# A change to a kernel

A Trainium2 kernel in raw Bass. Each change is traced through the code before it is run; then its result is given, and at the end why.

## The inputs

From the reference program:

~~~python
kernel_name = 'mk_hybrid_d1_jaxref_r8_ae5fc3'
~~~

The reference program's inputs, by name, type and shape:

~~~text
L0_attn_a_x: float32 [1, 2048, 128]
L0_attn_a_hawk_norm_gamma: float32 [128]
L0_attn_a_input_w: float32 [256, 128]
L0_attn_a_conv_w: float32 [128, 1, 4]
L0_attn_a_conv_b: float32 [128]
L0_attn_a_gates_w: float32 [256, 128]
L0_attn_a_gates_b: float32 [256]
L0_attn_a_forget_base: float32 [128]
L0_attn_a_output_w: float32 [128, 128]
L0_attn_a_gmlp_norm_gamma: float32 [128]
L0_attn_a_grow_w: float32 [512, 128]
L0_attn_a_shrink_w: float32 [128, 256]
L0_attn_b_ln_w: float32 [128]
L0_attn_b_ln_b: float32 [128]
L0_attn_b_Wq: float32 [128, 1024]
L0_attn_b_Wkv: float32 [128, 2048]
L0_attn_b_q_gamma: float32 [16, 1, 64]
L0_attn_b_k_gamma: float32 [16, 1, 64]
L0_attn_b_Wo: float32 [1024, 128]
L0_ffn_Wqkv: float32 [6, 128, 3072]
L0_ffn_q_scale: float32 [6, 64]
L0_ffn_k_scale: float32 [6, 64]
L0_ffn_Wo: float32 [6, 1024, 128]
L0_ffn_ln_g: float32 [6, 128]
L0_ffn_ln_b: float32 [6, 128]
L0_ffn_W1: float32 [6, 128, 682]
L0_ffn_b1: float32 [6, 682]
L0_ffn_W2: float32 [6, 341, 128]
L0_ffn_b2: float32 [6, 128]
~~~

## The kernel

This version passes the check below. Parts that the changes do not touch are left out, as marked.

~~~python
from contextlib import ExitStack
import numpy as np
import concourse.bass as bass
from concourse import mybir
ALU = mybir.AluOpType
ACT = mybir.ActivationFunctionType
AX = mybir.AxisListType
F32 = mybir.dt.float32
F32R = mybir.dt.float32r
BF16 = mybir.dt.bfloat16
P = 128
T = 2048
NT = T // P
H = 16
DH = 64
HP = H // 2
INNER = H * DH
WIN = 32
# ... lines 19 to 21 left out
GW = GT * P
NG = T // GW
FF = 341
FCH = [(0, 128), (128, 128), (256, 85)]
NEG = -1e30
class Signal:
    def __init__(self, sem, per_group, early=0):
        self.sem, self.per_group, self.early = sem, per_group, early
    def start(self, eng, nth):
        n = self.per_group - (self.early if nth else 0)
        if n:
            eng.sem_inc(self.sem, n)
    def wait(self, eng, turn, n):
        count = turn * self.per_group + (self.per_group + n + 1)
        if not isinstance(count, int) or count > 0:
            eng.wait_ge(self.sem, count)
class Settle:
    def __init__(self, sem):
        self.sem = sem
# ... lines 41 to 43 left out
    def __init__(self, sem):
        self.sem, self.n = sem, 0
# ... lines 46 to 48 left out
    def wait(self, eng):
        eng.wait_ge(self.sem, self.n)
def build_program(nc, d, out):
    ctx = ExitStack()
    with ctx:
        semaphores = {}
        def sem(name):
            if name not in semaphores:
                semaphores[name] = ctx.enter_context(nc.semaphore(name))
            return semaphores[name]
        stack_chain = Chain(sem("f_dve"))
        half_set = sem("half_set")
        settle = Settle(sem("settled"))
        def keep(name, shape, dt=F32):
            return ctx.enter_context(nc.sbuf_tensor(name, shape, dt))
        ps = ctx.enter_context(nc.psum_tensor("ps", [P, 8, 512], F32))
        xtok = keep("xtok", [P, NT, P])
        ident = keep("ident", [P, P])
# ... lines 67 to 120 left out
def layernorm_vector(v, chain, variance_ready, rstd_ready, src, dst, square, small, nth=1, eps=1e-5):
    mean, var, rstd = small[:, 0, 0:NT], small[:, 1, 0:NT], small[:, 2, 0:NT]
    chain.add(v.tensor_reduce(mean, src, axis=AX.X, op=ALU.add))
# ... lines 124 to 130 left out
    chain.add(v.tensor_reduce(var, square, axis=AX.X, op=ALU.add))
# ... lines 132 to 141 left out
    for b, bank in enumerate(banks):
# ... lines 143 to 148 left out
        def sb(name, shape, dt=F32):
            return mem.enter_context(nc.sbuf_tensor("a_" + name, shape, dt))
# ... lines 151 to 153 left out
        square = sb("square", [P, NT, P])
# ... lines 155 to 167 left out
        cols = sb("cols", [P, 16])
# ... lines 169 to 182 left out
    zpad, h_done, y_ps, y_sb, back_used = (sem(f"a_{n}") for n in ("zpad", "h", "y_ps", "y_sb", "back"))
# ... lines 184 to 188 left out
        for dst, src in ((w_in[:], d["input_wT"]), (w_gates[:], d["gates_wT"]), (w_out[:], d["output_wT"]),
                         (w_grow[:], d["grow_wT"]),
                         (w_shrink[:], d["shrink_wT"].rearrange("(c p) n -> p c n", p=P)),
                         (cw[:], d["conv_w"]), (G1, n(d["hawk_gamma"])), (G2, n(d["gmlp_gamma"])),
                         (CB, n(d["conv_b"])), (FB, n(d["forget_base"])),
                         (BF, n(d["gates_b"][0:P])), (BI, n(d["gates_b"][P:2 * P]))):
# ... lines 195 to 335 left out
        for m, dst, bias in ((0, forget, BF), (1, insig, BI)):
# ... lines 337 to 371 left out
    def halves(what, j, ahead=0):
# ... lines 373 to 375 left out
        n, ahead = (j + 1) % GT, (j + 1) // GT
# ... lines 377 to 387 left out
def at(index):
    return slice(index, index + 1) if isinstance(index, int) else bass.ds(index, 1)
def build_window_stack(nc, nth, chain, settle, ps, xtok, ident, identb, minus_half, small, d, sem, add_phase,
# ... lines 391 to 394 left out
        def sb(name, shape, dt=F32):
            return mem.enter_context(nc.sbuf_tensor(f"f{nth}_" + name, shape, dt))
        hT = sb("hT", [P, T])
        wqkv = sb("wqkv", [P, 3 * INNER])
        wo = sb("wo", [P, HP, P])
# ... lines 400 to 413 left out
        qk = [[sb(f"qk{i}{u}", [P, H, DH]) for u in range(2)] for i in range(2)]
# ... lines 415 to 418 left out
        pr = [sb(f"pr{i}", [P, H, 2 * WIN]) for i in range(2)]
        mx = sb("mx", [P, H])
        rs = [sb(f"rs{i}", [P, H]) for i in range(2)]
        pT = sb("pT", [P, HP, P])
        cn = sb("cn", [P, INNER])
        cT = sb("cT", [P, HP, P])
# ... lines 425 to 439 left out
    s_ps = signal("s_ps", GT, 1)
    pT_ps = signal("pT_ps", 2 * GT)
    ctx_ps = signal("ctx_ps", GT)
    cT_ps = signal("cT_ps", 2 * GT)
    o_ps = signal("o_ps", GT)
    ln_ps, xn_ps, ff_ps, y_ps = signal("ln_ps", 1), signal("xn_ps", 1), signal("ff_ps", 3), signal("y_ps", 1)
    squared = signal("squared", 2 * GT, 5)
    v_sb = signal("v_sb", GT, 2)
    qkT_sb = signal("qkT_sb", 4 * GT, 6)
    exp_sb = signal("exp_sb", GT, 1)
# ... lines 450 to 455 left out
    sums = signal("sums", 2 * GT, 5)
# ... lines 457 to 459 left out
    summed = signal("summed", GT, 1)
# ... lines 461 to 466 left out
    clamped, rinv = signal("clamped", 2 * GT, 5), signal("rinv", 2 * GT, 5)
# ... lines 468 to 470 left out
    consts = sem(f"f_consts")
# ... lines 472 to 504 left out
        what, j, ahead = order[i - step]
# ... lines 506 to 511 left out
        for dst, src in ((tabs[:], d["tabs"]), (mask32[:], d["masks"]), (decay[:], d["decay"])):
# ... lines 513 to 522 left out
        for half in range(2):
# ... lines 524 to 561 left out
        for h2 in range(2):
# ... lines 563 to 615 left out
        dst = wide_slot((what, j))
        for half in range(2):
# ... lines 618 to 627 left out
        for half in range(2):
# ... lines 629 to 637 left out
        dst = wide_slot(("s", j))
        qkT_sb.wait(pe, turn, 4 * j + 3)
        k_prev.wait(pe, turn, j)
        for half in range(2):
# ... lines 642 to 652 left out
    def transpose_probabilities(pe, turn, j):
        exp_sb.wait(pe, turn, j)
        for half in range(2):
            use = ("pT", 2 * j + half)
            wait_room(pe, turn, use)
            for c in range(4):
                hp = 4 * half + c
                src = pr[j % 2][:, 2 * hp:2 * hp + 2, :].rearrange("p a b -> p (a b)")
                last = pe.transpose(narrow_bank(use)[:, c * P:(c + 1) * P], src, ident[:])
            last.then_inc(pT_ps.sem, 1)
    def attend(pe, turn, j):
        wait_room(pe, turn, ("ctx", j))
        dst = wide_slot(("ctx", j))
        v_keys_wait(pe, turn, j)
        for hp in range(HP):
# ... lines 668 to 677 left out
        for half in range(2):
# ... lines 679 to 684 left out
    def project_out(pe, turn, j):
        wait_room(pe, turn, ("o", j))
        for hp in range(HP):
            if hp % 4 == 0:
                cT_sb.wait(pe, turn, 2 * j + hp // 4)
            last = pe.matmul(narrow_bank(("o", j))[:, 0:P], wo[:, hp, :], cT[:, hp, :],
                             start=(hp == 0), stop=(hp == HP - 1))
        last.then_inc(o_ps.sem, 1)
    def tensor_turn(pe, turn, layer, g):
# ... lines 694 to 697 left out
        for j in range(1, GT):
            n, projected = (j + 1) % GT, turn + (j + 1) // GT
# ... lines 700 to 738 left out
        for c, (o, m) in enumerate(FCH):
            wait_room(pe, turn, ("ff", c))
            dst = wide_slot(("ff", c))
# ... lines 742 to 752 left out
    def scalar(act):
# ... lines 754 to 760 left out
        begin, square_of, store_v, store_q, store_k, _, _, exponentials, _ = scalar_steps(act)
# ... lines 762 to 776 left out
    def scalar_steps(act):
        def shift(turn, group, dst, moved, ready):
            if isinstance(group, int):
                factor, cols = carried[DH:P, group:group + 1], slice(group * GW, (group + 1) * GW)
            else:
                factor, cols = carried[DH:P, bass.ds(group, 1)], bass.ds(group * GW, GW)
# ... lines 783 to 803 left out
        def store_k(turn, j):
            s_ps.wait(act, turn, j - 2)
            k_prev.wait(act, turn, j - 1)
            for half in range(2):
                qkT_ps.wait(act, turn, 4 * j + 2 + half)
                for h2 in range(2):
                    rows = slice(DH * h2, DH * h2 + DH)
# ... lines 811 to 814 left out
        def exponentials(turn, j):
            shifted.wait(act, turn, j)
            act.activation(pr[j % 2][:], pr[j % 2][:], ACT.Exp).then_inc(exp_sb.sem, 1)
# ... lines 818 to 828 left out
                               narrow_bank(("cT", 2 * j + half)), ACT.Copy).then_inc(cT_sb.sem, 1)
# ... lines 830 to 841 left out
    def scalar_turn(act, turn, layer, g):
# ... lines 843 to 845 left out
        for j in range(1, GT):
            n, projected = (j + 1) % GT, turn + (j + 1) // GT
# ... lines 848 to 889 left out
    def vector(v):
# ... lines 891 to 912 left out
        v.wait_ge(consts, 16 * N_CONSTS * (nth + 1))
# ... lines 914 to 917 left out
        exp_sb.wait(v, end, 0)
        k_prev.wait(v, end, 1)
        rotated.wait(v, end, 4)
        rinv.wait(v, end, 4)
# ... lines 922 to 929 left out
        v.sem_inc(x_next, 1)
    def vector_steps(v):
        def products(turn, j, u):
# ... lines 933 to 935 left out
            squared.wait(v, turn, 2 * j + u)
            src = wide_slot(("qk"[u], j)).rearrange("p (h c) -> p h c", c=DH)
# ... lines 938 to 940 left out
        def norms(turn, j, u):
            rinv.wait(v, turn, 2 * j + u - 4)
            v.tensor_reduce(stat[:, j % 2, u, :], sq[u][:], axis=AX.X, op=ALU.add).then_inc(sums.sem, 1)
        def normalise(turn, j, u):
            rotated.wait(v, turn, 2 * j + u)
            rinv.wait(v, turn, 2 * j + u)
            buf = qk[j % 2][u]
            v.tensor_tensor(buf[:], buf[:], stat[:, j % 2, u, :].unsqueeze(2).broadcast_to([P, H, DH]),
                            ALU.mult).then_inc(normed.sem, 1)
        def softmax(turn, j):
            src = wide_slot(("s", j)).rearrange("p (h c) -> p h c", c=2 * WIN)
            s_ps.wait(v, turn, j)
            v.tensor_reduce(mx[:], src, axis=AX.X, op=ALU.max).then_inc(maxed.sem, 1)
            maxed.wait(v, turn, j)
            pT_ps.wait(v, turn, 2 * j - 3)
            v.tensor_tensor(pr[j % 2][:], src, mx[:].unsqueeze(2).broadcast_to([P, H, 2 * WIN]),
                            ALU.subtract).then_inc(shifted.sem, 1)
        def sum_up(turn, j):
            exp_sb.wait(v, turn, j)
            v.tensor_reduce(rs[j % 2][:], pr[j % 2][:], axis=AX.X, op=ALU.add).then_inc(summed.sem, 1)
            summed.wait(v, turn, j)
            v.reciprocal(rs[j % 2][:], rs[j % 2][:]).then_inc(inverted.sem, 1)
# ... lines 963 to 971 left out
    def vector_first_tiles(v):
        products, norms, normalise, softmax, sum_up, _ = vector_steps(v)
# ... lines 974 to 983 left out
    def vector_turn(v, turn, layer, g):
        vec = lambda c, m=P: vecs[0:m, bass.ds(layer, 1), c]
        products, norms, normalise, softmax, sum_up, divide = vector_steps(v)
        def add_attention(j):
            o_ps.wait(v, turn, j)
            if j == 0:
                xs_sb.wait(v, turn, 0)
            at = hT[:, bass.ds(g * GW + j * P, P)]
            v.tensor_tensor(at, at, narrow_bank(("o", j))[:, 0:P], ALU.add).then_inc(x1.sem, 1)
        for j in range(1, GT):
            n, projected = (j + 1) % GT, turn + (j + 1) // GT
# ... lines 995 to 1012 left out
        bank = narrow_bank(("ln", 0)).rearrange("p (t c) -> p t c", c=P)
# ... lines 1014 to 1031 left out
        for c, (o, m) in enumerate(FCH):
            gelu_sb.wait(v, turn, c)
            y_ps.wait(v, turn, -1)
            v.scalar_tensor_tensor(uT[0:m, c, :], wide_slot(("ff", c))[0:m, GW:2 * GW], vec(3 + c, m),
                                   gl[0:m, c % 2, :], ALU.add, ALU.mult).then_inc(u_sb.sem, 1)
# ... lines 1037 to 1040 left out
        at = hT[:, bass.ds(g * GW, GW)]
        v.scalar_tensor_tensor(at, wide_slot(("y", 0))[:, 0:GW], vec(2), at, ALU.add, ALU.add) \
            .then_inc(x2.sem, 1)
    def gpsimd(pool):
        for s in (tab_sb, clamped, rinv, rotated, k_prev, rstd_a, rstd_sb):
# ... lines 1046 to 1048 left out
        pool.wait_ge(consts, 16 * N_CONSTS * (nth + 1))
# ... lines 1050 to 1060 left out
        with pool.Fori(0, DEPTH) as layer:
            with pool.Fori(0, NG) as g:
                gpsimd_turn(pool, base + layer * NG + g, layer, g)
    def tables(pool, turn, layer, group, j):
        prod_sb.wait(pool, turn, 2 * j - 3)
        settle(pool)
        pool.tensor_tensor(tab[j % 2][:].rearrange("p u s c -> p (u s) c"),
                           tabs[:, at(group * GT + j), :, :, :].rearrange("p t u s c -> p (t u s) c"),
                           gains[:, at(layer), :, :].rearrange("p l u c -> p (l u) c")
                           .unsqueeze(2).broadcast_to([P, 2, 2, DH]), ALU.mult).then_inc(tab_sb.sem, 1)
    def rotate(pool, turn, j, u):
        half = DH // 2
        dst, src = qk[j % 2][u], prod[u]
        prod_sb.wait(pool, turn, 2 * j + u)
        qkT_ps.wait(pool, turn, 4 * (j - 2) + 2 * u + 1)
        pool.tensor_tensor(dst[:, :, 0:half], src[:, :, 0, 0:half], src[:, :, 1, half:], ALU.add)
        pool.tensor_tensor(dst[:, :, half:], src[:, :, 0, half:], src[:, :, 1, 0:half], ALU.add) \
            .then_inc(rotated.sem, 1)
        st = stat[:, j % 2, u, :]
        sums.wait(pool, turn, 2 * j + u)
        settle(pool)
        pool.tensor_scalar(st, st, 1e-24, None, ALU.max).then_inc(clamped.sem, 1)
        clamped.wait(pool, turn, 2 * j + u)
        pool.tensor_tensor(st, st, minus_half[:, 0:H], ALU.pow).then_inc(rinv.sem, 1)
    def previous_keys(pool, turn, j):
        qkT_sb.wait(pool, turn, 4 * j - 1)
        s_ps.wait(pool, turn, j - 2)
        settle(pool)
        pool.tensor_scalar(kT[j % 2][:, :, :, 0:WIN], kT[1 - j % 2][:, :, :, P:P + WIN], decay[:, 0:1],
                           None, ALU.mult).then_inc(k_prev.sem, 1)
    def gpsimd_turn(pool, turn, layer, g):
        following, following_layer = (g + 1) % NG, layer + ((g + 1) // NG)
        for j in range(1, GT):
            if j == GT - 1:
                tables(pool, turn + 1, following_layer, following, 0)
            elif j > 1:
                tables(pool, turn, layer, g, j + 1)
            projected = turn + (j + 1) // GT
            if j > 1:
                previous_keys(pool, turn, j)
                rotate(pool, projected, (j + 1) % GT, 0)
            rotate(pool, projected, (j + 1) % GT, 1)
# ... lines 1103 to 1106 left out
        settle(pool)
        pool.tensor_scalar(rstd[:], mv[:, :, 1], 1e-5, None, ALU.add).then_inc(rstd_a.sem, 1)
        rstd_a.wait(pool, turn, 0)
        pool.tensor_tensor(rstd[:], rstd[:], minus_half[:, 0:GT], ALU.pow).then_inc(rstd_sb.sem, 1)
        rotate(pool, turn + 1, 1, 1)
        tables(pool, turn + 1, following_layer, following, 2)
        previous_keys(pool, turn + 1, 1)
        rotate(pool, turn + 1, 2, 0)
# ... lines 1115 to 1123 stand in the diff
        xT = sb("xT", [P, T])
        w = [sb(f"w{i}", [P, 3, P]) for i in range(2)]
        wo = sb("wo", [P, H, P])
        qkv = sb("qkv", [P, NT, 3 * P])
        q2 = sb("q2", [P, T], F32R)
        k_hi = sb("k_hi", [P, T], F32R)
        k_lo = sb("k_lo", [P, T], F32R)
# ... lines 1131 to 1147 stand in the diff
        half = sb("half", [P, 4 * NT])
        lnx = qkv[:].rearrange("p t c -> p (t c)")[:, 0:T].rearrange("p (t c) -> p t c", c=P)
        lnsq = twice[0]
# ... lines 1151 to 1167 stand in the diff
            sp.dma_start(wo[DH * h2:DH * h2 + DH, :, :], d["b_Wo"].rearrange("(h c) n -> c h n", c=DH)) \
# ... lines 1169 to 1409 stand in the diff
    inv_freq = (1.0 / np.float32(10000.0) ** (half / np.float32(DH))).astype(np.float32)
    t = np.arange(T, dtype=np.float32)
    freqs = (t[:, None] * inv_freq[None, :]).astype(np.float32)
    cos, sin = np.cos(freqs.astype(np.float64)), np.sin(freqs.astype(np.float64))
    base = ((half + np.float32(0.4 * DH)) / np.float32(1.4 * DH)).astype(np.float64)
    power = (np.arange(T) % P - P // 2) / (WIN // 2)
    scale = base[None, :] ** power[:, None]
    tabs = np.zeros((T, 2, 2, DH))
    for u, s in enumerate((8.0 * scale, 1.0 / scale)):
# ... lines 1419 to 1424 left out
    general = np.where(masked, NEG, 0.0)
    first = np.where(masked | ((np.arange(P)[:, None] < WIN) & (key < 0)), NEG, 0.0)
    masks = np.stack([first, general], 1)
    decay = np.tile(np.concatenate([base, base]) ** (P / (WIN // 2)), 2)[:, None]
    return {
        "tabs": tabs, "masks": masks.astype(np.float32), "decay": decay.astype(np.float32),
        "ident": np.eye(P, dtype=np.float32),
    }
def kernel(**inputs):
# ... lines 1434 to 1436 left out
    arrays = {
# ... lines 1438 to 1445 left out
        "b_Wkv": a["attn_b_Wkv"], "b_q_gamma": a["attn_b_q_gamma"].reshape(H, DH),
        "b_k_gamma": a["attn_b_k_gamma"].reshape(H, DH), "b_Wo": a["attn_b_Wo"],
# ... lines 1448 to 1460 left out
~~~

## The check

Each version is built for the chip and then run in the instruction-level simulator with its race detector on. The run must end, and the outputs must be finite and agree with the reference within bounds. A version can fail by a data race, a semaphore race, a deadlock, NaN or inf, wrong values, a read of memory that it has not written, or a refusal by the build. The simulator fills memory that was never written with NaN and refuses most reads of bytes that still belong to an earlier tile.

## Change 1, to the kernel above

~~~diff
--- before.py
+++ after.py
@@ -1115,9 +1115,11 @@
     N_CONSTS = 3 + 2 + 3 + 6
     add_phase(sync=sync, tensor=tensor, scalar=scalar, vector=vector, gpsimd=gpsimd)
 def build_full_attention(nc, settle, ps, xtok, ident, minus_half, small, d, sem, add_phase, x_ready, x_next):
-    NS, NU = NT, 2 * NT
     NKB = T // 512
-    QG = 4
+    QG = 2
+    NGR = NT // QG
+    KB = NT // NKB
+    PT_BANK, C_BANK, O_BANK = 4, 6, 7
     with ExitStack() as mem:
         def sb(name, shape, dt=F32):
             return mem.enter_context(nc.sbuf_tensor("b_" + name, shape, dt))
@@ -1131,17 +1133,17 @@
         both = sb("both", [P, 2, NT, P])
         twice = [both[:, i] for i in range(2)]
         square = both[:].rearrange("p u t c -> p (u t c)").rearrange("p (t c) -> p t c", c=2 * P)
-        gam = sb("gam", [P, 2, H])
+        gam = sb("gam", [P, 2, H + 1])
         lnv = sb("lnv", [P, 2])
         pr = [sb(f"pr{i}", [P, T]) for i in range(2)]
         v2 = sb("v2", [P, NT, 2, 2, DH], F32R)
-        p_hi = sb("p_hi", [P, NT, QG, P], F32R)
-        p_lo = sb("p_lo", [P, NT, QG, P], F32R)
+        p_hi = [sb(f"p_hi{i}", [P, NT, QG, P], F32R) for i in range(2)]
+        p_lo = [sb(f"p_lo{i}", [P, NT, QG, P], F32R) for i in range(2)]
         mx = sb("mx", [P, 2, NKB])
         nm = sb("nm", [P, 2])
-        rs = sb("rs", [P, 2, QG, NKB])
+        rs = sb("rs", [P, 4, QG, NKB])
         ri = sb("ri", [P, 2, 2, QG])
-        cT = sb("cT", [P, QG * P])
+        cT = sb("cT", [P, 2, QG * P])
         y = sb("y", [P, NT, P])
         ssq = sb("ssq", [P, 4 * NT])
         rinv = sb("rinv", [P, 4 * NT])
@@ -1151,17 +1153,24 @@
     chain = Chain(sem("b_dve"))
     var1, rstd1, var2, rstd2 = (sem(f"b_norm{i}") for i in range(4))
     normed, xT_ps, xT_sb = sem("b_normed"), sem("b_xT_ps"), sem("b_xT_sb")
-    consts, half_set, gam_set = sem("b_consts"), sem("b_half"), sem("b_gam")
+    consts, half_set, gam_set, summed = sem("b_consts"), sem("b_half"), sem("b_gam"), sem("b_summed")
     w_ld = [sem(f"b_w_ld{i}") for i in range(2)]
-    qkv_ps, qkv_sb = sem("b_qkv_ps"), sem("b_qkv_sb")
-    squared, ss_sb, rinv_sb, qk_sb = (sem(f"b_{n}") for n in ("squared", "ss", "rinv", "qk"))
-    dup_ps, hi_sb, lo_sb = sem("b_dup_ps"), sem("b_hi_sb"), sem("b_lo_sb")
-    s_ps, bank_max, neg_max, exp_sb = (sem(f"b_{n}") for n in ("s_ps", "bank_max", "neg_max", "exp"))
-    pT_ps, p_hi_sb, p_lo_sb, c_sb, o_ps, y_sb = (sem(f"b_{n}") for n in
-                                                      ("pT_ps", "p_hi", "p_lo", "c_sb", "o_ps", "y"))
-    v_hi, v_lo, pv_kt = sem("b_v_hi"), sem("b_v_lo"), sem("b_pv")
-    rsum, rrec, y_zero = sem("b_rsum"), sem("b_rrec"), sem("b_y_zero")
     N_CONSTS = 8
+    class Count:
+        def __init__(self, name, ahead=0):
+            self.sem, self.ahead = sem("b_" + name), ahead + 1
+        def start(self, eng):
+            eng.sem_inc(self.sem, self.ahead)
+        def wait(self, eng, n):
+            eng.wait_ge(self.sem, self.ahead + n)
+    qkv_ps, dup_ps = Count("qkv_ps"), Count("dup_ps")
+    s_ps, pT_ps, pv_kt, o_ps = Count("s_ps"), Count("pT_ps", 2 * NKB), Count("pv", 2 * NKB), Count("o_ps", 2)
+    qkv_sb, v_hi, hi_sb = Count("qkv_sb"), Count("v_hi"), Count("hi_sb")
+    exp_sb, p_hi_sb, c_sb = Count("exp", 2 * NKB), Count("p_hi"), Count("c_sb", 1)
+    ss_sb, v_lo, lo_sb, sq_sums = Count("ss"), Count("v_lo"), Count("lo_sb"), Count("sq_sums")
+    bank_max, neg_max, p_lo_sb = Count("bank_max"), Count("neg_max"), Count("p_lo", 2)
+    rsum, rrec, y_sb = Count("rsum"), Count("rrec"), Count("y", QG)
+    squared, rinv_sb, qk_sb = Count("squared"), Count("rinv"), Count("qk")
     def sync(sp):
         sp.wait_ge(x_ready, 1)
         for h2 in range(2):
@@ -1169,241 +1178,360 @@
                 .then_inc(consts, 16)
         for u, name in enumerate(("b_q_gamma", "b_k_gamma")):
             for h2 in range(2):
-                sp.dma_start(gam[DH * h2:DH * h2 + DH, u, :], d[name].rearrange("h c -> c h"),
+                sp.dma_start(gam[DH * h2:DH * h2 + DH, u, 0:H], d[name].rearrange("h c -> c h"),
                              allow_slow_non_contiguous=True).then_inc(consts, 16)
         for c, name in enumerate(("b_ln_w", "b_ln_b")):
             sp.dma_start(lnv[:, c:c + 1], d[name].rearrange("(p a) -> p a", a=1)).then_inc(consts, 16)
-        for hp in range(HP):
-            if hp >= 2:
-                sp.wait_ge(qkv_ps, NT * (hp - 1))
+        for pair in range(HP + 1):
+            if pair >= 2:
+                qkv_ps.wait(sp, NT * (pair - 1))
+            hp = pair % HP
             for u in range(3):
                 src = d["b_Wq"][:, hp * P:(hp + 1) * P] if u == 0 else \
                     d["b_Wkv"][:, (u - 1) * INNER + hp * P:(u - 1) * INNER + (hp + 1) * P]
-                sp.dma_start(w[hp % 2][:, u, :], src).then_inc(w_ld[hp % 2], 16)
+                sp.dma_start(w[pair % 2][:, u, :], src).then_inc(w_ld[pair % 2], 16)
+    def unit(head, i):
+        return head * NT + i
+    def values_steps(i):
+        if i == NT:
+            return [(NGR - 2, (2, 3)), (NGR - 1, (0, 1, 2, 3))]
+        if i < 3:
+            return []
+        g = (i - 3) // 2
+        return [(g, (0, 1) if i % 2 else (2, 3))] if g < NGR - 1 else []
+    def result_group(i):
+        return (i - 5) // 2 if i >= 5 and i % 2 else None
+    def projected(i):
+        return (2 * i - 2, 2 * i - 1) if 1 <= i <= NT // 2 else ()
     def tensor(pe):
-        for s in (dup_ps, o_ps):
-            pe.sem_inc(s, 1)
-        pe.sem_inc(pv_kt, 1 + NKB)
+        for s in (qkv_ps, dup_ps, s_ps, pT_ps, pv_kt, o_ps):
+            s.start(pe)
         pe.wait_ge(normed, 1)
         transpose_tiles(pe, ps, lambda t: lnx[:, t, :], ident, range(4), xT_ps)
         pe.wait_ge(xT_sb, 4)
         pe.wait_ge(consts, 16 * N_CONSTS)
+        pe.wait_ge(w_ld[0], 48)
+        for t in range(NT):
+            project_tile(pe, 0, 0, t, 4)
+        for u in range(2):
+            for b in range(NKB):
+                lay_out(pe, 0, u, b)
         with pe.Fori(0, HP // 2) as hq:
             for e in range(2):
-                pe.wait_ge(w_ld[e], hq * 48 + 48)
-                tensor_pair(pe, 2 * hq + e, e)
-    def tensor_pair(pe, hp, parity):
-        pe.wait_ge(y_sb, 1 + hp * NU)
-        for t in range(NT):
-            if t >= 4:
-                pe.wait_ge(qkv_sb, 1 + hp * NT + (t - 3))
-            pe.matmul(ps[:, t % 4, 0:3 * P], xT[:, t * P:(t + 1) * P],
-                      w[parity][:].rearrange("p u c -> p (u c)"), start=True, stop=True).then_inc(qkv_ps, 1)
-        for h2 in range(2):
-            n = 0
-            if h2:
-                pe.wait_ge(y_sb, 1 + hp * NU + NT)
-            for u in range(2):
-                pe.wait_ge(qk_sb, 1 + hp * 4 + 2 * h2 + u + 1)
-                for b in range(4):
-                    if u:
-                        pe.wait_ge(lo_sb, hp * 16 + 8 * h2 + b + 1)
-                    for k in range(4):
-                        t = 4 * b + k
-                        last = pe.transpose(ps[:, b, k * P:(k + 1) * P], twice[u][:, t, :], ident[:])
-                    last.then_inc(dup_ps, 1)
-            pe.wait_ge(lo_sb, hp * 16 + 8 * h2 + 8)
-            pe.wait_ge(v_lo, hp + 1)
-            for i in range(NT + 1):
-                if i < NT:
-                    score_unit(pe, hp, h2, i)
-                if i:
-                    transpose_unit(pe, hp, h2, i - 1)
-                if i and i % QG == 0:
-                    attend_group(pe, hp, h2, i // QG - 1)
-    def unit(hp, h2, i):
-        return hp * NU + (h2 * NT + i)
-    def score_unit(pe, hp, h2, i):
-        un = unit(hp, h2, i)
-        for b in range(NKB):
-            if i:
-                pe.wait_ge(exp_sb, (un - 1) * NKB + b + 1)
-            pe.matmul(ps[:, b, :], q2[:, i * P:(i + 1) * P], k_hi[:, 512 * b:512 * b + 512],
-                      start=True, stop=False)
-            pe.matmul(ps[:, b, :], q2[:, i * P:(i + 1) * P], k_lo[:, 512 * b:512 * b + 512],
-                      start=False, stop=True).then_inc(s_ps, 1)
-    def transpose_unit(pe, hp, h2, i):
-        un = unit(hp, h2, i)
-        for b in range(NKB):
-            pe.wait_ge(exp_sb, un * NKB + b + 1)
-            pe.wait_ge(p_lo_sb, un * NKB + b)
-            for k in range(4):
-                last = pe.transpose(ps[:, 4 + b % 2, k * P:(k + 1) * P],
-                                    pr[i % 2][:, (4 * b + k) * P:(4 * b + k + 1) * P], ident[:])
-            last.then_inc(pT_ps, 1)
-    def group(hp, h2, q):
-        return hp * (NU // QG) + (h2 * (NT // QG) + q)
-    def attend_group(pe, hp, h2, q):
-        gn = group(hp, h2, q)
-        pe.wait_ge(c_sb, 1 + gn)
-        for b in range(NKB):
-            pe.wait_ge(p_lo_sb, 1 + unit(hp, h2, QG * q + QG - 1) * NKB + b + 1)
-            for k in range(4):
-                t = 4 * b + k
-                for part in (p_hi, p_lo):
-                    last = pe.matmul(ps[:, 6, :], v2[:, t, h2].rearrange("p r c -> p (r c)"),
-                                     part[:, t].rearrange("p a b -> p (a b)"),
-                                     start=(t == 0 and part is p_hi), stop=(t == NT - 1 and part is p_lo))
-            last.then_inc(pv_kt, 1)
-        pe.wait_ge(c_sb, 1 + gn + 1)
-        pe.wait_ge(y_sb, 1 + unit(hp, h2, QG * q))
+                pair = 2 * hq + e
+                for h2 in range(2):
+                    tensor_head(pe, pair, 2 * pair + h2, h2, e, hq)
+    def project_tile(pe, pair, parity, t, ring):
+        bank = 8 - ring + t % ring
+        qkv_sb.wait(pe, pair * NT + max(t - ring + 1, 0))
+        pe.matmul(ps[:, bank, 0:3 * P], xT[:, t * P:(t + 1) * P], w[parity][:].rearrange("p u c -> p (u c)"),
+                  start=True, stop=True).then_inc(qkv_ps.sem, 1)
+    def lay_out(pe, head, u, b):
+        qk_sb.wait(pe, head * 2 + u + 1)
+        if u == 0:
+            exp_sb.wait(pe, unit(head, -1) * NKB + b + 1)
+        else:
+            lo_sb.wait(pe, head * 8 + b + 1)
+        for k in range(KB):
+            last = pe.transpose(ps[:, b, k * P:(k + 1) * P], twice[u][:, KB * b + k, :], ident[:])
+        last.then_inc(dup_ps.sem, 1)
+    def score(pe, head, i, b):
+        if i:
+            exp_sb.wait(pe, unit(head, i - 1) * NKB + b + 1)
+        else:
+            lo_sb.wait(pe, head * 8 + 4 + b + 1)
+        pe.matmul(ps[:, b, :], q2[:, i * P:(i + 1) * P], k_hi[:, 512 * b:512 * b + 512], start=True, stop=False)
+        pe.matmul(ps[:, b, :], q2[:, i * P:(i + 1) * P], k_lo[:, 512 * b:512 * b + 512],
+                  start=False, stop=True).then_inc(s_ps.sem, 1)
+    def transpose_probabilities(pe, head, i, b):
+        n = unit(head, i) * NKB + b
+        exp_sb.wait(pe, n + 1)
+        p_lo_sb.wait(pe, n - 1)
+        for k in range(KB):
+            last = pe.transpose(ps[:, PT_BANK + b % 2, k * P:(k + 1) * P],
+                                pr[i % 2][:, (KB * b + k) * P:(KB * b + k + 1) * P], ident[:])
+        last.then_inc(pT_ps.sem, 1)
+    def times_values(pe, head, h2, g, b):
+        if b == 0:
+            c_sb.wait(pe, head * NGR + g)
+        p_lo_sb.wait(pe, unit(head, QG * g + QG - 1) * NKB + b + 1)
+        for k in range(KB):
+            t = KB * b + k
+            for part in (p_hi[g % 2], p_lo[g % 2]):
+                last = pe.matmul(ps[:, C_BANK, 0:QG * P], v2[:, t, h2].rearrange("p r c -> p (r c)"),
+                                 part[:, t].rearrange("p a b -> p (a b)"),
+                                 start=(t == 0 and part is p_hi[g % 2]),
+                                 stop=(t == NT - 1 and part is p_lo[g % 2]))
+        last.then_inc(pv_kt.sem, 1)
+    def project_out(pe, head, g, copied):
+        c_sb.wait(pe, head * NGR + g + 1)
+        y_sb.wait(pe, (head * NGR + g) * QG)
+        qkv_sb.wait(pe, copied)
         settle(pe)
         for r in range(QG):
-            last = pe.matmul(ps[:, 7, r * P:(r + 1) * P], cT[:, r * P:(r + 1) * P],
-                             wo[:, bass.ds(2 * hp + h2, 1), :].rearrange("p a n -> p (a n)"),
-                             start=True, stop=True)
-        last.then_inc(o_ps, 1)
+            last = pe.matmul(ps[:, O_BANK, r * P:(r + 1) * P], cT[:, g % 2, r * P:(r + 1) * P],
+                             wo[:, at(head), :].rearrange("p a n -> p (a n)"), start=True, stop=True)
+        last.then_inc(o_ps.sem, 1)
+    def tensor_head(pe, pair, head, h2, e, hq):
+        for b in range(NKB):
+            score(pe, head, 0, b)
+        if h2:
+            pe.wait_ge(w_ld[1 - e], (hq + e) * 48 + 48)
+            settle(pe)
+        for i in range(NT + 1):
+            values = [(g, b) for g, banks in values_steps(i) for b in banks]
+            tiles = projected(i) if h2 else ()
+            copied = (pair + 1) * NT + (max(min(2 * i - 1, NT), 0) if h2 else 0)
+            def ahead(b):
+                if i + 1 < NT:
+                    score(pe, head, i + 1, b)
+                elif i + 1 == NT:
+                    lay_out(pe, head + 1, 0, b)
+                else:
+                    lay_out(pe, head + 1, 1, b)
+            def values_piece():
+                if values:
+                    times_values(pe, head, h2, *values.pop(0))
+            if h2 == 0 and i == 3:
+                v_lo.wait(pe, pair + 1)
+            ahead(0)
+            ahead(1)
+            if i < NT:
+                transpose_probabilities(pe, head, i, 0)
+            if tiles:
+                y_sb.wait(pe, (head * NGR + max((i - 5 + 1) // 2, 0)) * QG)
+                project_tile(pe, pair + 1, 1 - e, tiles[0], 1)
+            ahead(2)
+            values_piece()
+            if i < NT:
+                transpose_probabilities(pe, head, i, 1)
+            g = result_group(i)
+            if g is not None and i < NT:
+                project_out(pe, head, g, copied)
+            ahead(3)
+            values_piece()
+            if i < NT:
+                transpose_probabilities(pe, head, i, 2)
+                transpose_probabilities(pe, head, i, 3)
+            if tiles:
+                y_sb.wait(pe, (head * NGR + (g + 1 if g is not None else max((i - 5 + 1) // 2, 0))) * QG)
+                project_tile(pe, pair + 1, 1 - e, tiles[1], 1)
+            while values:
+                values_piece()
+        copied = (pair + 1) * NT + (NT if h2 else 0)
+        project_out(pe, head, NGR - 2, copied)
+        project_out(pe, head, NGR - 1, copied)
     def scalar(act):
-        for s in (qkv_sb, c_sb):
-            act.sem_inc(s, 1)
+        for s in (qkv_sb, v_hi, hi_sb, exp_sb, p_hi_sb, c_sb):
+            s.start(act)
         act.wait_ge(consts, 16 * N_CONSTS)
         for b in range(4):
             act.wait_ge(xT_ps, b + 1)
             act.activation(xT[:, 512 * b:512 * b + 512], ps[:, b, :], ACT.Identity, scale=lnv[:, 0:1],
                            bias=lnv[:, 1:2]).then_inc(xT_sb, 1)
+        for t in range(NT):
+            copy_tile(act, 0, t, 4)
         act.wait_ge(gam_set, 1)
-        with act.Fori(0, HP) as hp:
-            for t in range(NT):
-                act.wait_ge(qkv_ps, hp * NT + t + 1)
-                act.activation(qkv[:, t, :], ps[:, t % 4, 0:3 * P], ACT.Copy).then_inc(qkv_sb, 1)
-            act.wait_ge(qkv_sb, 1 + hp * NT + NT)
-            act.wait_ge(ss_sb, 1 + hp)
-            act.wait_ge(dup_ps, 1 + hp * 16)
-            act.activation(square, qkv[:, :, 0:2 * P], ACT.Square).then_inc(squared, 1)
-            act.activation(v2[:, :, :, 0, :], qkv[:, :, 2 * P:].rearrange("p t (h c) -> p t h c", c=DH),
-                           ACT.Copy).then_inc(v_hi, 1)
-            for h2 in range(2):
-                for u in range(2):
-                    dst = q2 if u == 0 else k_hi
-                    for b in range(4):
-                        act.wait_ge(dup_ps, 1 + hp * 16 + 8 * h2 + 4 * u + b + 1)
-                        settle(act)
-                        act.activation(dst[:, 512 * b:512 * b + 512], ps[:, b, :], ACT.Copy,
-                                       scale=gain(u, hp, h2)).then_inc(hi_sb, 1)
-                for i in range(NT + 1):
-                    if i:
-                        high_parts(act, hp, h2, i - 1, (0, 1))
-                    if i < NT:
-                        un = unit(hp, h2, i)
-                        act.wait_ge(neg_max, un + 1)
-                        if i >= 2:
-                            act.wait_ge(pT_ps, (un - 1) * NKB)
-                    for b in range(NKB):
-                        if i < NT:
-                            act.activation(pr[i % 2][:, 512 * b:512 * b + 512], ps[:, b, :], ACT.Exp,
-                                           bias=nm[:, i % 2:i % 2 + 1],
-                                           accum_out=rs[:, i // QG % 2, i % QG, b:b + 1]).then_inc(exp_sb, 1)
-                        if i and b in (1, 2):
-                            high_parts(act, hp, h2, i - 1, (b + 1,))
-                    if i and i % QG == 0:
-                        gn = group(hp, h2, i // QG - 1)
-                        act.wait_ge(pv_kt, 1 + (gn + 2) * NKB)
-                        act.activation(cT[:], ps[:, 6, :], ACT.Copy).then_inc(c_sb, 1)
-    def high_parts(act, hp, h2, i, banks):
-        un = unit(hp, h2, i)
-        for b in banks:
-            act.wait_ge(pT_ps, un * NKB + b + 1)
-            act.wait_ge(pv_kt, 1 + group(hp, h2, i // QG) * NKB + b + 1)
-            act.activation(p_hi[:, 4 * b:4 * b + 4, i % QG, :],
-                           ps[:, 4 + b % 2, :].rearrange("p (a c) -> p a c", c=P), ACT.Copy) \
-                .then_inc(p_hi_sb, 1)
-    def gain(u, hp, h2, rows=slice(0, P)):
-        return gam[rows, u, bass.ds(2 * hp + h2, 1)]
+        for u in range(2):
+            for b in range(NKB):
+                high_of(act, 0, u, b)
+        with act.Fori(0, HP // 2) as hq:
+            for e in range(2):
+                for h2 in range(2):
+                    scalar_head(act, 2 * hq + e, 2 * (2 * hq + e) + h2, h2)
+    def copy_tile(act, pair, t, ring):
+        if t == 0:
+            qk_sb.wait(act, pair * 4)
+            v_lo.wait(act, pair)
+        qkv_ps.wait(act, pair * NT + t + 1)
+        act.activation(qkv[:, t, :], ps[:, 8 - ring + t % ring, 0:3 * P], ACT.Copy).then_inc(qkv_sb.sem, 1)
+    def gain(u, head, rows=slice(0, P)):
+        return gam[rows, u, at(head)]
+    def high_of(act, head, u, b):
+        dup_ps.wait(act, head * 8 + 4 * u + b + 1)
+        settle(act)
+        act.activation((q2, k_hi)[u][:, 512 * b:512 * b + 512], ps[:, b, :], ACT.Copy,
+                       scale=gain(u, head)).then_inc(hi_sb.sem, 1)
+    def high_parts(act, head, i, b):
+        g = i // QG
+        pT_ps.wait(act, unit(head, i) * NKB + b + 1)
+        pv_kt.wait(act, (head * NGR + g - 2) * NKB + b + 1)
+        act.activation(p_hi[g % 2][:, KB * b:KB * b + KB, i % QG, :],
+                       ps[:, PT_BANK + b % 2, :].rearrange("p (a c) -> p a c", c=P), ACT.Copy) \
+            .then_inc(p_hi_sb.sem, 1)
+    def store_result(act, head, g):
+        pv_kt.wait(act, (head * NGR + g) * NKB + NKB)
+        o_ps.wait(act, head * NGR + g - 1)
+        act.activation(cT[:, g % 2, :], ps[:, C_BANK, 0:QG * P], ACT.Copy).then_inc(c_sb.sem, 1)
+    def scalar_head(act, pair, head, h2):
+        for i in range(NT + 1):
+            tiles = projected(i) if h2 else ()
+            last_tiles = projected(i - 1) if h2 else ()
+            g = result_group(i)
+            def exponentials(b):
+                if i < NT:
+                    neg_max.wait(act, unit(head, i) + 1)
+                    pT_ps.wait(act, unit(head, i - 1) * NKB)
+                    act.activation(pr[i % 2][:, 512 * b:512 * b + 512], ps[:, b, :], ACT.Exp,
+                                   bias=nm[:, i % 2:i % 2 + 1],
+                                   accum_out=rs[:, i // QG % 4, i % QG, b:b + 1]).then_inc(exp_sb.sem, 1)
+            exponentials(0)
+            if g is not None and i < NT:
+                store_result(act, head, g)
+            if last_tiles:
+                copy_tile(act, pair + 1, last_tiles[1], 1)
+            if i:
+                high_parts(act, head, i - 1, 2)
+            exponentials(1)
+            if tiles:
+                copy_tile(act, pair + 1, tiles[0], 1)
+            if i:
+                high_parts(act, head, i - 1, 3)
+            exponentials(2)
+            exponentials(3)
+            if i == 0 and h2 == 0:
+                pv_kt.wait(act, head * NGR * NKB)
+                qkv_sb.wait(act, pair * NT + NT)
+                act.activation(v2[:, :, :, 0, :], qkv[:, :, 2 * P:].rearrange("p t (h c) -> p t h c", c=DH),
+                               ACT.Copy).then_inc(v_hi.sem, 1)
+            if i < NT:
+                high_parts(act, head, i, 0)
+                high_parts(act, head, i, 1)
+            if i + 1 >= NT:
+                for b in range(NKB):
+                    high_of(act, head + 1, i + 1 - NT, b)
+        store_result(act, head, NGR - 2)
+        store_result(act, head, NGR - 1)
     def vector(v):
-        for s in (ss_sb, y_sb, qk_sb, p_lo_sb):
-            v.sem_inc(s, 1)
+        for s in (ss_sb, v_lo, lo_sb, sq_sums, bank_max, neg_max, p_lo_sb, rsum, rrec, y_sb):
+            s.start(v)
         v.wait_ge(x_ready, 1)
         layernorm_vector(v, chain, var1, rstd1, xtok[:], lnx, lnsq, small)
         layernorm_vector(v, chain, var2, rstd2, lnx, lnx, lnsq, small)
         v.sem_inc(normed, 1)
-        v.memset(y[:], 0.0).then_inc(y_zero, 1)
+        v.memset(y[:], 0.0)
+        v.memset(gam[:, :, H:], 0.0)
         v.memset(half[:], -0.5).then_inc(half_set, 1)
         v.wait_ge(consts, 16 * N_CONSTS)
-        v.tensor_scalar(gam[:], gam[:], 8.0, None, ALU.mult).then_inc(gam_set, 1)
+        v.tensor_scalar(gam[:, :, 0:H], gam[:, :, 0:H], 8.0, None, ALU.mult).then_inc(gam_set, 1)
         v.wait_ge(gam_set, 1)
-        with v.Fori(0, HP) as hp:
-            v.wait_ge(squared, hp + 1)
-            chain_ss = v.tensor_reduce(ssq[:], square.rearrange("p t (h c) -> p (t h) c", c=DH),
-                                       axis=AX.X, op=ALU.add)
-            chain_ss.then_inc(rsum, 1)
-            v.wait_ge(rsum, hp * (NU // QG + 1) + 1)
-            v.tensor_scalar(ssq[:], ssq[:], 1.0 / DH, 1e-8, ALU.mult, ALU.add).then_inc(ss_sb, 1)
-            v.wait_ge(v_hi, hp + 1)
-            v.tensor_tensor(v2[:, :, :, 1, :], qkv[:, :, 2 * P:].rearrange("p t (h c) -> p t h c", c=DH),
-                            v2[:, :, :, 0, :].bitcast(F32), ALU.subtract).then_inc(v_lo, 1)
-            v.wait_ge(rinv_sb, hp + 1)
-            for h2 in range(2):
-                for u in range(2):
-                    v.wait_ge(dup_ps, 1 + hp * 16 + max(8 * (h2 - 1) + 4 * u + 4, 0))
-                    at = u * P + DH * h2
-                    v.tensor_tensor(
-                        twice[u].rearrange("p t (r c) -> p t r c", c=DH),
-                        qkv[:, :, at:at + DH].unsqueeze(2).broadcast_to([P, NT, 2, DH]),
-                        rinv[:].rearrange("p (t s) -> p t s", s=4)[:, :, 2 * u + h2:2 * u + h2 + 1]
-                        .unsqueeze(3).broadcast_to([P, NT, 2, DH]), ALU.mult).then_inc(qk_sb, 1)
-                for u in range(2):
-                    for b in range(4):
-                        v.wait_ge(hi_sb, hp * 16 + 8 * h2 + 4 * u + b + 1)
-                        rows = slice(DH, P) if u == 0 else slice(0, P)
-                        hi, lo = (q2, q2) if u == 0 else (k_hi, k_lo)
-                        cols = slice(512 * b, 512 * b + 512)
-                        v.scalar_tensor_tensor(lo[rows, cols], ps[rows, b, :], gain(u, hp, h2, rows),
-                                               hi[rows, cols].bitcast(F32), ALU.mult, ALU.subtract) \
-                            .then_inc(lo_sb, 1)
-                for i in range(NT + 1):
-                    if i < NT:
-                        un = unit(hp, h2, i)
-                        for b in range(NKB):
-                            v.wait_ge(s_ps, un * NKB + b + 1)
-                            v.tensor_reduce(mx[:, i % 2, b:b + 1], ps[:, b, :], axis=AX.X, op=ALU.max) \
-                                .then_inc(bank_max, 1)
-                        v.wait_ge(bank_max, un * NKB + NKB)
-                        if i >= 2:
-                            v.wait_ge(exp_sb, (un - 1) * NKB)
-                        v.tensor_reduce(nm[:, i % 2:i % 2 + 1], mx[:, i % 2, :], axis=AX.X, op=ALU.max,
-                                        negate=True).then_inc(neg_max, 1)
-                    if i:
-                        un = unit(hp, h2, i - 1)
-                        for b in range(NKB):
-                            v.wait_ge(p_hi_sb, un * NKB + b + 1)
-                            at = (slice(None), slice(4 * b, 4 * b + 4), (i - 1) % QG)
-                            v.tensor_tensor(p_lo[at], ps[:, 4 + b % 2, :].rearrange("p (a c) -> p a c", c=P),
-                                            p_hi[at].bitcast(F32), ALU.subtract).then_inc(p_lo_sb, 1)
-                    if i and i % QG == 0:
-                        q = i // QG - 1
-                        gn = group(hp, h2, q)
-                        sums, inverse = ri[:, q % 2, 0, :], ri[:, q % 2, 1, :]
-                        v.tensor_reduce(sums, rs[:, q % 2], axis=AX.X, op=ALU.add).then_inc(rsum, 1)
-                        v.wait_ge(rsum, hp * (NU // QG + 1) + (h2 * (NT // QG) + q + 2))
-                        v.reciprocal(inverse, sums).then_inc(rrec, 1)
-                        v.wait_ge(rrec, gn + 1)
-                        v.wait_ge(o_ps, 1 + gn + 1)
-                        for r in range(QG):
-                            t = QG * q + r
-                            v.scalar_tensor_tensor(y[:, t, :], ps[:, 7, r * P:(r + 1) * P], inverse[:, r:r + 1],
-                                                   y[:, t, :], ALU.mult, ALU.add).then_inc(y_sb, 1)
-        v.wait_ge(y_sb, 1 + HP * NU)
+        for c in range(4):
+            sum_squares(v, 0, c)
+        mean_squares(v, 0)
+        for u in range(2):
+            for b in range(NKB):
+                low_of(v, 0, u, b)
+        with v.Fori(0, HP // 2) as hq:
+            for e in range(2):
+                for h2 in range(2):
+                    vector_head(v, 2 * hq + e, 2 * (2 * hq + e) + h2, h2)
+        qk_sb.wait(v, 4 * HP + 2)
         chain.add(v.tensor_tensor(xtok[:], xtok[:], y[:], ALU.add))
         chain.wait(v)
         v.sem_inc(x_next, 1)
+    def sum_squares(v, pair, c):
+        squared.wait(v, pair * 4 + c + 1)
+        if c == 0:
+            rinv_sb.wait(v, pair)
+        v.tensor_reduce(ssq[:, 16 * c:16 * c + 16],
+                        square[:, 4 * c:4 * c + 4, :].rearrange("p t (h c) -> p (t h) c", c=DH),
+                        axis=AX.X, op=ALU.add).then_inc(sq_sums.sem, 1)
+    def mean_squares(v, pair):
+        sq_sums.wait(v, pair * 4 + 4)
+        v.tensor_scalar(ssq[:], ssq[:], 1.0 / DH, 1e-8, ALU.mult, ALU.add).then_inc(ss_sb.sem, 1)
+    def low_of(v, head, u, b):
+        hi_sb.wait(v, head * 8 + 4 * u + b + 1)
+        rows = slice(DH, P) if u == 0 else slice(0, P)
+        hi, lo = (q2, q2) if u == 0 else (k_hi, k_lo)
+        cols = slice(512 * b, 512 * b + 512)
+        v.scalar_tensor_tensor(lo[rows, cols], ps[rows, b, :], gain(u, head, rows), hi[rows, cols].bitcast(F32),
+                               ALU.mult, ALU.subtract).then_inc(lo_sb.sem, 1)
+    def low_parts(v, head, i, b):
+        p_hi_sb.wait(v, unit(head, i) * NKB + b + 1)
+        where = (slice(None), slice(KB * b, KB * b + KB), i % QG)
+        g = i // QG
+        v.tensor_tensor(p_lo[g % 2][where], ps[:, PT_BANK + b % 2, :].rearrange("p (a c) -> p a c", c=P),
+                        p_hi[g % 2][where].bitcast(F32), ALU.subtract).then_inc(p_lo_sb.sem, 1)
+    def maximum(v, head, i, b):
+        s_ps.wait(v, unit(head, i) * NKB + b + 1)
+        v.tensor_reduce(mx[:, i % 2, b:b + 1], ps[:, b, :], axis=AX.X, op=ALU.max).then_inc(bank_max.sem, 1)
+        if b == NKB - 1:
+            bank_max.wait(v, unit(head, i) * NKB + NKB)
+            exp_sb.wait(v, unit(head, i - 1) * NKB)
+            v.tensor_reduce(nm[:, i % 2:i % 2 + 1], mx[:, i % 2, :], axis=AX.X, op=ALU.max,
+                            negate=True).then_inc(neg_max.sem, 1)
+    def add_result(v, head, g):
+        gn = head * NGR + g
+        sums, inverse = ri[:, g % 2, 0, :], ri[:, g % 2, 1, :]
+        exp_sb.wait(v, unit(head, QG * g + QG) * NKB)
+        v.tensor_reduce(sums, rs[:, g % 4], axis=AX.X, op=ALU.add).then_inc(rsum.sem, 1)
+        rsum.wait(v, gn + 1)
+        v.reciprocal(inverse, sums).then_inc(rrec.sem, 1)
+        rrec.wait(v, gn + 1)
+        y_sb.wait(v, gn * QG)
+        o_ps.wait(v, gn + 1)
+        for r in range(QG):
+            t = QG * g + r
+            v.scalar_tensor_tensor(y[:, t, :], ps[:, O_BANK, r * P:(r + 1) * P], inverse[:, r:r + 1],
+                                   y[:, t, :], ALU.mult, ALU.add).then_inc(y_sb.sem, 1)
+    def vector_head(v, pair, head, h2):
+        for b in range(NKB):
+            maximum(v, head, 0, b)
+        for i in range(NT + 1):
+            g = result_group(i)
+            for b in range(NKB):
+                if i + 1 < NT:
+                    maximum(v, head, i + 1, b)
+                if i and b < 2:
+                    low_parts(v, head, i - 1, b + 2)
+            if g is not None and i < NT:
+                add_result(v, head, g)
+            if i == 0 and h2 == 0:
+                v_hi.wait(v, pair + 1)
+                v.tensor_tensor(v2[:, :, :, 1, :], qkv[:, :, 2 * P:].rearrange("p t (h c) -> p t h c", c=DH),
+                                v2[:, :, :, 0, :].bitcast(F32), ALU.subtract).then_inc(v_lo.sem, 1)
+            if i < NT:
+                low_parts(v, head, i, 0)
+                low_parts(v, head, i, 1)
+            if h2 and i in (4, 6, 8, 10):
+                sum_squares(v, pair + 1, (i - 4) // 2)
+            if h2 and i == 10:
+                mean_squares(v, pair + 1)
+            if i + 1 >= NT:
+                for b in range(NKB):
+                    low_of(v, head + 1, i + 1 - NT, b)
+        add_result(v, head, NGR - 2)
+        add_result(v, head, NGR - 1)
     def gpsimd(pool):
+        for s in (squared, rinv_sb, qk_sb):
+            s.start(pool)
         layernorm_gpsimd(pool, var1, rstd1, small, minus_half)
         layernorm_gpsimd(pool, var2, rstd2, small, minus_half)
         pool.wait_ge(half_set, 1)
-        with pool.Fori(0, HP) as hp:
-            pool.wait_ge(ss_sb, 1 + hp + 1)
-            pool.wait_ge(qk_sb, 1 + hp * 4)
-            pool.tensor_tensor(rinv[:], ssq[:], half[:], ALU.pow).then_inc(rinv_sb, 1)
+        norms(pool, 0)
+        normalise(pool, 0, 0)
+        with pool.Fori(0, HP) as pair:
+            normalise(pool, 2 * pair + 1, 1)
+            norms(pool, pair + 1)
+            normalise(pool, 2 * pair + 2, 0)
+    def norms(pool, pair):
+        dup_ps.wait(pool, pair * 16)
+        for c in range(4):
+            qkv_sb.wait(pool, pair * NT + 4 * c + 4)
+            part = qkv[:, 4 * c:4 * c + 4, 0:2 * P]
+            pool.tensor_tensor(square[:, 4 * c:4 * c + 4, :], part, part, ALU.mult).then_inc(squared.sem, 1)
+        ss_sb.wait(pool, pair + 1)
+        pool.tensor_tensor(rinv[:], ssq[:], half[:], ALU.pow).then_inc(rinv_sb.sem, 1)
+        rinv_sb.wait(pool, pair + 1)
+    def normalise(pool, head, h2):
+        for u in range(2):
+            dup_ps.wait(pool, head * 8 - 4 + 4 * u if h2 else head * 8)
+            first = u * P + DH * h2
+            pool.tensor_tensor(
+                twice[u].rearrange("p t (r c) -> p t r c", c=DH),
+                qkv[:, :, first:first + DH].unsqueeze(2).broadcast_to([P, NT, 2, DH]),
+                rinv[:].rearrange("p (t s) -> p t s", s=4)[:, :, 2 * u + h2:2 * u + h2 + 1]
+                .unsqueeze(3).broadcast_to([P, NT, 2, DH]), ALU.mult).then_inc(qk_sb.sem, 1)
     add_phase(sync=sync, tensor=tensor, scalar=scalar, vector=vector, gpsimd=gpsimd)
 def shape_constants():
     half = np.arange(0, DH, 2, dtype=np.float32)
~~~

### Trace

1. Hunks in order.
- Constants: QG 4→2, NGR=8, KB=4, PT_BANK 4, C_BANK 6, O_BANK 7.
- Buffers: gam gains column H; p_hi and p_lo become two half-size buffers; rs is [P,4,2,4]; cT is [P,2,256].
- Semaphores: most become `Count` objects; y_zero goes; sq_sums and summed come.
- sync: nine weight loads into w[pair%2].
- tensor: pair 0 is projected in a prologue; pair+1 is projected inside odd heads through bank 7; the next head's layout is folded into i=15 and i=16.
- scalar and vector: same restructuring; ssq is built in four chunks; the final wait becomes qk_sb.
- gpsimd: takes over squaring and normalising.

2. Space. p_hi: 16·4·128·4 = 32768 bytes before, 2·16384 after. p_lo is the same. cT stays at 2048 and rs at 128. gam grows by 8 bytes. There is no material growth.

3. Count starts. Is every counter started by the engine that increments it? PE starts qkv_ps, dup_ps, s_ps, pT_ps, pv_kt, o_ps; ACT starts qkv_sb, v_hi, hi_sb, exp_sb, p_hi_sb, c_sb; DVE starts ten; Pool starts squared, rinv_sb, qk_sb. All match their `then_inc` sites. Lowest thresholds: pv 9−8+1=2, exp 9−3=6, p_lo 3−1=2, o_ps 3−1=2. All are positive and met by the start.

4. Weights. `qkv_ps.wait(sp, NT * (pair - 1))`: pair 2 waits for 16 projections, which are pair 0's use of w[0]. PE waits `(hq + e) * 48 + 48` on w_ld[1−e]. Pair 1 (hq=0, e=0) needs 48 on w_ld[1]; pair 2 (hq=0, e=1) needs 96 on w_ld[0]; pair 8 (hq=3, e=1) needs 240, and five loads give 240. Closed.

5. Column 16 of gam. `high_of(act, head + 1, ...)` for head 15 reads gam column 16. `v.memset(gam[:, :, H:], 0.0)` writes it before DVE's gam_set increment, and ACT waits gam_set. The DMAs write only 0:H. It is written and in bounds.

6. Prologue. Projections use banks 4 to 7 with `qkv_sb.wait(pe, ... max(t - ring + 1, 0))`: t=4 needs one copy. Layout u=0 goes to banks 0 to 3, read last by the xT copies, and xT_sb≥4 closes that. Layout u=1 waits lo_sb b+1. Pool's `square` aliases `both`, whose lnsq use ended before normed. Closed.

7. Score and softmax steps, at i=6 of a head. score(7,b) waits exp(6,b). maximum(7,3) then sets nm[1] after exp through unit 5. exp(7) overwrites pr[1] after `pT_ps.wait(act, unit(head, i - 1) * NKB)`, so unit 5 is transposed. transpose(i,2) waits p_lo for (i,0), which DVE does at the end of its iteration i after high_parts(i,0) on ACT. No cycle appears. rs slot g%4: group g is written at i=2g after neg_max of that unit, which DVE issues after add_result(g−4) at its iteration 2g−3. Closed.

8. Values. Group g, for g up to 5, runs at PE i=3+2g (banks 0,1) and 4+2g (banks 2,3). ACT copies it at i=5+2g. times_values of g+1, also at i=5+2g, waits c_sb for g+1 copies, so bank 6 is free. high_parts of g waits pv of g−2, ending at PE i=2g; its banks 2 and 3 come at ACT i=2g+1. The order is feasible and the halves of p_hi are safe.

9. Bank 7 sharing, odd head, i=5. Tile 8 waits y for zero groups of this head and qkv_sb for eight tiles. ACT copies tile 7 after store_result(0) at i=5, and pv group 0 ended at i=4. project_out(0) waits 2·5−1=9 copies, so tile 8 is out. Tile 9 waits `g + 1` = 1 group of y, which DVE adds at i=5 after maximum(6,3), for which ahead(3) is already issued. At i=9 copied is 16, and ACT takes tile 15 there. Closed.

10. Head tail. At i=15 lay_out(head+1,0,b) waits exp of unit 15; at i=16 u=1 waits lo_sb of u=0. times_values(7,0) waits for group 6's copy, which ACT makes after high_of(head+1,1,·); all four layouts were issued earlier. store_result(7) needs o_ps of group 5 only. project_out(7) waits y through group 6. No deadlock.

11. Pool. normalise(2p+1,1) waits dup_ps head·8−4 and head·8, meaning twice[0] and twice[1] of the previous head were transposed. norms(p+1) waits 16(p+1), all layouts of head 2p+1. Chunk c needs tile 4c+3, copied at ACT i=2c+3; DVE sums at i=4+2c. rinv is followed by `rinv_sb.wait(pool, pair + 1)`. qkv is overwritten only after qk_sb 4(pair+1) and v_lo. Closed.

12. y at its start. The memset lost its own semaphore. DVE's first read of y comes after `v.wait_ge(gam_set, 1)`, whose increment is on a DVE instruction behind the memset on a strict FIFO queue. That covers it.

13. y at the end. The removed line is `v.wait_ge(y_sb, 1 + HP * NU)`, replaced by `qk_sb.wait(v, 4 * HP + 2)`. Does that order the last y writes before `v.tensor_tensor(xtok[:], xtok[:], y[:], ALU.add)`? Pool's increments are 2 + 8·4 = 34 = 4·8+2, so the wait ends. But the 34th belongs to normalise(16,0), which runs during head 15 and depends on nothing after. lay_out(16,1,·) at i=16 already needs it, so it is met before add_result(15,7).

14. The tail of DVE's queue is therefore add_result(15,6), then add_result(15,7), whose `y_sb.wait(v, gn * QG)` has gn=127 and covers 254 increments, groups up to 126. Then come two `scalar_tensor_tensor` into y[:,14] and y[:,15] with y_sb, then the already met qk_sb wait, then the read of all y. Nothing waits for increments 255 and 256. `chain.wait(v)` comes after the add.

15. Does queue order suffice? The Trainium skill's VectorE page says the drain does not make a same-engine read after write safe: without a semaphore, the tail of a just-written tile was seen stale. The printed code waits on itself at other such places, e.g. `rsum.wait(v, gn + 1)` and `rrec.wait(v, gn + 1)`. So the last y writes and the final read are unordered. Chain.add's body is left out, but it receives an instruction already issued.

16. Weighing. Banks, buffers, counters and progress close. The one fault is the missing wait on y_sb before the final add, present on every schedule. The values might still come out right in the simulator, but the detector should report an unordered write and read of y. Forecast: a data race at the end of the phase. The remaining doubt is whether the detector orders same-queue VectorE accesses.

Verdict before the run: it fails with a data race (chance of passing: 27 in 100).

### Result

The version failed with a data race.

~~~text
RaceCondition: Single-core race (core 0)
READ(b_y) without proper synchronization with prior op WRITE(b_y) which is DVE instruction #4665, but this READ is only synchronized with DVE instructions through #4664.
Prior Instruction I-8678 : DVE TensorScalarPtr wait:S[b_o_ps]>=R[DVE_tmp_8675] out=[dt.float32@b_y_set+1792:[[2048, 128], [1, 128]]] in=[dt.float32@ps_set+3584:[[4096, 128], [1, 128]], dt.float32@b_ri_set+6:[[8, 128], [1, 1]], dt.float32@b_y_set+1792:[[2048, 128], [1, 128]]] op0=AluOpType.mult reverse0=False op1=AluOpType.add reverse1=False apply_transpose=False is_tensor_scalar_addr=False is_scalar_tensor_tensor=True is_tensor_tensor_scan=False negate_second_output=False  update:S[b_y]++1
Current Instruction I-8683 : DVE TensorTensor wait:S[b_qk]>=35 out=[dt.float32@xtok_set:[[2048, 128], [1, 2048]]] in=[dt.float32@xtok_set:[[2048, 128], [1, 2048]], dt.float32@b_y_set:[[2048, 128], [1, 2048]]] op=AluOpType.add  update:S[b_dve]++1
~~~

## Trying a fix

Steps 13 to 15 found it. I-8678, DVE #4665, writes y[:, 14]: `b_y` offset 1792 is 14·128, with bank 7 and `b_ri` +6 for g=7. I-8683 waits only for `b_qk` at 35 and is covered through #4664. The repair must await all 256 result writes.

~~~diff
--- before.py
+++ after.py
@@ -1427,4 +1427,5 @@
                     vector_head(v, 2 * hq + e, 2 * (2 * hq + e) + h2, h2)
         qk_sb.wait(v, 4 * HP + 2)
+        y_sb.wait(v, H * NT)
         chain.add(v.tensor_tensor(xtok[:], xtok[:], y[:], ALU.add))
         chain.wait(v)
~~~

`H * NT` is 256, so with ahead 3 the wait is for 259. The start gives 3 and sixteen heads give 8·2 each, so it is reached exactly, by DVE instructions already queued: no deadlock. Both last writes, y[:, 14] and y[:, 15], are then complete before the add. The `qk_sb` wait stays for Pool's last work. The remaining risk is wrong values or a fault after this phase, which the first message could hide; it weighs little. Chance of passing: 86 in 100.

The patched version passed the check.

The run confirms that awaiting all 256 result writes before the add removes the reported race, and that the wait ends; the patched version was not run on a chip. The patch cures the fault and keeps the whole change. It gives up only a possible overlap of the add with the last result writes. The `qk_sb` wait stays in place, and no run tested the phase's end without it. The printed code shows no other place to mend.

## Why change 1 failed

The message supplies the rule: order on the DVE queue alone does not synchronize a read with an earlier write. Before the change, `v.wait_ge(y_sb, 1 + HP * NU)` protected the add.

On a chip. The VectorE page says the drain does not make such a read safe, but one intervening op removed the measured staleness. Tile 15's write follows tile 14's, and tile 15's columns are read last, so harm is unclear.

The trace in hindsight. Steps 13 to 15 decided it: the replaced wait, and the two last writes that no wait covered.

Step 3 is false in "exp 9−3=6" as the lowest threshold. `exp_sb.wait(v, unit(head, i - 1) * NKB)` in `maximum` at head 0, i = 0 gives 9 − 4 = 5, still met by the start of 9.

The first result settles step 16's doubt: the detector does not order same-queue VectorE accesses by the queue. Step 15 left open what `Chain.add` does, as its body is left out. The patched version passed with one added wait, so steps 4 to 12 hid no second fault that the check finds.

To carry over. When a rewrite replaces the wait before a phase's final read, count the increments that the new wait covers against the last writes of that buffer, same-engine VectorE writes included.
